# A change to a kernel

A Trainium2 kernel in raw Bass. Each change is traced through the code before it is run; then its result is given, and at the end why.

## The inputs

The reference program's inputs, by name, type and shape:

~~~text
x: float32 [64, 256, 256]
ctx_1024: float32 [64, 77, 256]
L0_xattn_wq: float32 [256, 1024]
L0_xattn_wk: float32 [256, 1024]
L0_xattn_wv: float32 [256, 1024]
L0_xattn_wo: float32 [1024, 256]
L0_xattn_norm_w: float32 [256]
L1_xattn_mq_w: float32 [16, 256, 16]
L1_xattn_mq_b: float32 [16, 16]
L1_xattn_mk_w: float32 [16, 256, 16]
L1_xattn_mk_b: float32 [16, 16]
L1_xattn_mv_w: float32 [16, 256, 16]
L1_xattn_mv_b: float32 [16, 16]
L1_xattn_m_proj_w: float32 [256, 256]
L1_xattn_m_proj_b: float32 [256]
L1_xattn_cq_w: float32 [16, 256, 16]
L1_xattn_cq_b: float32 [16, 16]
L1_xattn_ck_w: float32 [16, 256, 16]
L1_xattn_ck_b: float32 [16, 16]
L1_xattn_cv_w: float32 [16, 256, 16]
L1_xattn_cv_b: float32 [16, 16]
L1_xattn_c_proj_w: float32 [256, 256]
L1_xattn_c_proj_b: float32 [256]
L1_xattn_f_w1: float32 [256, 1024]
L1_xattn_f_b1: float32 [1024]
L1_xattn_f_w2: float32 [1024, 256]
L1_xattn_f_b2: float32 [256]
L1_xattn_ln1_g: float32 [256]
L1_xattn_ln1_b: float32 [256]
L1_xattn_ln2_g: float32 [256]
L1_xattn_ln2_b: float32 [256]
L1_xattn_ln3_g: float32 [256]
L1_xattn_ln3_b: float32 [256]
~~~

## The kernel

This version passes the check below. Parts that the changes do not touch are left out, as marked.

~~~python
from contextlib import ExitStack
import concourse.bass as bass
from concourse import mybir
ALU = mybir.AluOpType
ACT = mybir.ActivationFunctionType
AX_X = mybir.AxisListType.X
AX_XY = mybir.AxisListType.XY
F32 = mybir.dt.float32
F32R = mybir.dt.float32r
BF16 = mybir.dt.bfloat16
P = 128
EPS_RMS = 1e-6
EPS_LN = 1e-5
MASKED = -1e30
RINGS = {"bank": 8, "split": 1, "chain": 1, "max": 1, "msplit": 1, "asplit": 1}
USES = {
# ... lines 17 to 38 stand in the diff
    for word in text.split():
        name, *numbers = word.rstrip("+-").split(".")
        step = (name, *map(int, numbers))
        order.append(step)
# ... lines 43 to 53 left out
        self.before, self.per_turn, self.turn = before, per_turn, turn
        self.at = {r: 0 for r in RINGS}
        self.of = {}
# ... lines 57 to 69 left out
        self.of[step] = taken
        return taken
def wait(eng, sem, value):
    if not (isinstance(value, int) and value < 1):
        eng.wait_ge(sem, value)
def decoder(nc, x, ctx, w, out):
    NB, T, C = x.shape
    S = ctx.shape[1]
    H = 16
    KT = C // P
    TT = T // P
    D0 = w["wq0"].shape[1] // H
    D1 = C // H
    M0 = H * D0 // P
    MF = w["f1"].shape[1] // P
    assert (T, C, S, D0, D1) == (256, 256, 77, 64, 16)
    def part(*stages):
# ... lines 87 to 89 left out
    before = {r: [0] * n for r, n in RINGS.items()}
# ... lines 91 to 94 left out
        before = {r: [a + count * b for a, b in zip(before[r], uses[r])] for r in RINGS}
    with ExitStack() as stack:
        def sb(name, shape, dt=F32):
            return stack.enter_context(nc.sbuf_tensor(name, shape, dt))
        def sem(name):
            return stack.enter_context(nc.semaphore(name))
# ... lines 101 to 103 left out
        for n in split_names:
            rows, cols = w[n].shape
            wh[n] = sb("hi_" + n, [P, rows // P, cols], F32R)
            wl[n] = sb("lo_" + n, [P, rows // P, cols], F32R)
        wk0 = sb("wk0", [P, KT, H * D0])
        wo0 = sb("wo0", [P, M0, C])
        wf2 = sb("wf2", [P, MF, C])
# ... lines 111 to 120 stand in the diff
        row = sb("row", [P, 3, C])
        head_of32, head_of64 = sb("head_of32", [P, H], F32R), sb("head_of64", [P, H], F32R)
        sum_pick = sb("sum_pick", [P, 4, 32])
# ... lines 124 to 141 stand in the diff
        vc = sb("vc", [P, H // 2, 3 * D1])
        x1 = sb("x1", [P, TT, C])
        xr = sb("xr", [P, TT, C])
        xs = sb("xs", [P, TT, C])
        z = sb("z", [P, TT, C])
        zTh, zTl = sb("zTh", [P, KT, T], F32R), sb("zTl", [P, KT, T], F32R)
        q1T = sb("q1T", [P, KT, T])
        k1bd = sb("k1bd", [P, KT, 2, T])
        v1 = sb("v1", [P, TT, H // 2, 3 * D1])
        at = z
        y = xr
        negmax = [sb(f"negmax{i}", [P, TT, H]) for i in range(2)]
        mparts = [sb(f"mparts{i}", [P, TT, 4, 2, H], F32R) for i in range(2)]
        maxT = [sb(f"maxT{i}", [P, T], F32R) for i in range(2)]
        probs0 = sb("probs0", [P, 8, 512])
        probs1 = sb("probs1", [P, 8, 512])
        hT = coT
        rsum0 = sb("rsum0", [P, T])
# ... lines 160 to 165 stand in the diff
        maxed = sem("maxed")
        hi_done = sem("hi_done")
        m_ready = sem("m_ready")
        pv_done, a_hi, a_lo = sem("pv_done"), sem("a_hi"), sem("a_lo")
# ... lines 170 to 177 stand in the diff
        xr_ready = sem("xr_ready")
        y_ready, y_stored = sem("y_ready"), sem("y_stored")
        w_in = [sem("w_in0"), sem("w_in1")]
        w_free = [sem("w_free0"), sem("w_free1")]
        w_hi, w_bias = sem("w_hi"), sem("w_bias")
        consts_in, consts_made, consts_ready = sem("consts_in"), sem("consts_made"), sem("consts_ready")
        bias_products, bias_read, setup_step = sem("bias_products"), sem("bias_read"), sem("setup_step")
        def bank(s):
            return ps[:, s, :]
        x_v = x.rearrange("b (t p) c -> b p t c", p=P)
        out_v = out.rearrange("b (t p) c -> b p t c", p=P)
        WEIGHTS = [("wq0", 0, None), ("wv0", None, None), ("f1", 3, 2),
# ... lines 190 to 192 left out
        def staged(i):
            rows, cols = w[WEIGHTS[i][0]].shape
            return stage_w[i % 2][:, 0:rows // P * cols].rearrange("p (k n) -> p k n", n=cols)
        def orders(eng, run):
            for order, before, uses, count, batch in turns:
                if batch is not None:
                    run(order, Counts(before, None, 0), batch)
                else:
                    with eng.Fori(0, NB - 2) as i:
                        run(order, Counts(before, uses, i), (i + 1, i, i + 2))
# ... lines 203 to 209 stand in the diff
        def split_tile(step):
            if step[0] == "ctx":
                return cTh[:], cTl[:], KT, S
            if step == ("turn", 0):
                return xTh[:], xTl[:], KT, T
            ts = slice(step[2] * P, step[2] * P + P)
            return zTh[:, :, ts], zTl[:, :, ts], KT, P
# ... lines 217 to 223 stand in the diff
                if n in ("wk0", "ck", "wo0", "f2"):
                    src = src.rearrange("(k p) n -> p k n", p=P)
                sp.dma_start(tile, src).then_inc(consts_in, 16)
            sp.dma_start(row[:, :, :], w["rows"].unsqueeze(0).to_broadcast([P, 3, C])).then_inc(consts_in, 16)
            for i, (n, _g, _s) in enumerate(WEIGHTS):
                if i >= 2:
                    sp.wait_ge(w_free[i % 2], i // 2)
# ... lines 231 to 253 stand in the diff
            sp.wait_ge(y_stored, 16 * NB + 16)
        @block.gpsimd
        def _(pool):
            nc.gpsimd.memset(ident[:], 0.0).then_inc(consts_made, 1)
            nc.gpsimd.memset(causal[:], 0.0).then_inc(consts_made, 1)
            nc.gpsimd.memset(minus_half[:], -0.5).then_inc(consts_made, 1)
            nc.gpsimd.memset(sum_pick[:], 0.0).then_inc(consts_made, 1)
# ... lines 261 to 270 stand in the diff
                                    pattern=[[-1, P]], channel_multiplier=1).then_inc(consts_made, 1)
            for i in range(4):
# ... lines 273 to 279 stand in the diff
                nc.gpsimd.tensor_tensor(rstd[:, stage, ts], veps[:, stage, ts], minus_half[:, ts],
                                        ALU.pow).then_inc(rstd_ready[stage], 1)
            def run(order, c, batch):
                for step in order:
                    b, u, n = batch[stage_of(step)], c.next(step), step[0]
                    if n == "rms":
                        inverse_root(0, b + 1, slice(0, TT))
# ... lines 287 to 293 left out
                    elif n == "norm" and step[1] == 1:
                        t = step[2]
                        pool.wait_ge(norm_ready[1], b * 6 + t + 1)
                        nc.gpsimd.tensor_tensor(x1[:, t, :], x1[:, t, :], row[:, 0, :], ALU.add).then_inc(xr_ready, 1)
# ... lines 298 to 304 left out
        def _(act):
            def copy(o, i):
                return nc.scalar.copy(o, i)
            def landed(u, j=0):
                s, v, _ = u["bank"][j]
                act.wait_ge(full[s], v)
                return s
            def value_columns(dst, src, s):
# ... lines 313 to 315 left out
                ins.then_inc(free[s], 1)
            def pair_keys(dst, s, width, which):
                for m in range(KT):
                    for e in range(2):
                        ins = nc.scalar.activation(dst[:, m, e, :], bank(s)[:, m * width:(m + 1) * width], ACT.Identity,
                                                   bias=kbias[:, which, m, e:e + 1], scale=parity[:, e:e + 1])
                ins.then_inc(free[s], 1)
            def run(order, c, batch):
                for step in order:
                    b, u, n = batch[stage_of(step)], c.next(step), step[0]
                    if n in ("turn", "ctx"):
                        hi, _, rows, cols = split_tile(step)
                        s = landed(u)
                        copy(hi, bank(s)[:, 0:rows * cols].rearrange("p (a b) -> p a b", b=cols)).then_inc(hi_done, 1)
                    elif n == "q0":
                        s = landed(u)
                        copy(q0T[:, 2 * step[1]:2 * step[1] + 2, :],
# ... lines 333 to 340 stand in the diff
                    elif n == "cv":
                        s = landed(u)
                        value_columns(vc[0:S, :, :], bank(s)[0:S, 0:C], s)
                    elif n == "v1":
                        s = landed(u)
                        value_columns(v1[:, :, :, :].rearrange("p t g d -> p (t g) d"), bank(s), s)
                    elif n == "mt":
# ... lines 348 to 359 stand in the diff
                            s = landed(u, r)
                            nc.scalar.activation(probs_slot(step, r), bank(s), ACT.Exp).then_inc(free[s], 1)
                    elif n == "pv0":
                        s = landed(u)
                        i = step[1]
                        copy(coT[:, 2 * i:2 * i + 2, :], bank(s).rearrange("p (a b) -> p a b", b=T)).then_inc(free[s], 1)
                    elif n == "pv":
                        (s, v, _), = u["bank"]
                        m = step[2]
                        act.wait_ge(free[s], v)
                        copy(zTh[:, m, :], at[:, m, :]).then_inc(a_hi, 1)
                    elif n == "q1":
                        s = landed(u)
                        for m in range(KT):
                            ins = nc.scalar.activation(q1T[:, m, :], bank(s)[:, m * T:(m + 1) * T], ACT.Identity,
                                                       bias=qbias[:, step[1] - 1, m:m + 1], scale=float(D1) ** -0.5)
                        ins.then_inc(free[s], 1)
# ... lines 377 to 380 left out
                    elif n == "h":
                        s = landed(u)
                        for m in range(2):
                            ins = nc.scalar.activation(hT[:, 2 * step[1] + m, :], bank(s)[:, m * T:(m + 1) * T], ACT.Relu,
                                                       bias=bias_h[:, 2 * step[1] + m:2 * step[1] + m + 1])
                        ins.then_inc(free[s], 1)
# ... lines 387 to 389 left out
        def _(dve):
            steps = [0]
            def done(ins):
                steps[0] += 1
# ... lines 394 to 400 stand in the diff
            rows_of = ident[:, :].rearrange("p (g a h) -> p h g a", a=2, h=H)
            done(nc.vector.tensor_reduce(z[:, 0, 0:H], rows_of, AX_XY, ALU.add))
            done(nc.vector.tensor_copy(head_of32[:], z[:, 0, 0:H]))
            done(nc.vector.tensor_reduce(z[:, 0, 0:H], rows_of[:, :, ::2], AX_XY, ALU.add))
            done(nc.vector.tensor_copy(head_of64[:], z[:, 0, 0:H]))
            for i in range(4):
                one_row = ident[:, :].rearrange("p (c j) -> p c j", c=4)[:, :, i:i + 1].to_broadcast([P, 4, D0])
                done(nc.vector.tensor_copy(head_rows[:, 4 * i:4 * i + 4, :], one_row))
            for i, (n, g, s) in enumerate(WEIGHTS):
                dve.wait_ge(w_in[i % 2], 16 * (i // 2 + 1))
                src = staged(i)
                for k in range(src.shape[1]):
                    if g is None:
                        nc.vector.tensor_copy(wh[n][:, k, :], src[:, k, :]).then_inc(w_hi, 1)
                    else:
                        nc.vector.tensor_scalar(wh[n][:, k, :], src[:, k, :], gain[:, g, k:k + 1], None,
                                                ALU.mult).then_inc(w_hi, 1)
# ... lines 418 to 424 left out
                if s is not None:
                    dve.wait_ge(bias_products, sum(1 for m in WEIGHTS[:i + 1] if m[2] is not None))
                    cols = src.shape[2] // P
                    dst = bias_h[:, :] if n == "f1" else bias[:, BIAS[n], :]
                    done(nc.vector.tensor_tensor(dst, ps[:, 0, 0:cols], dst, ALU.add))
                    dve.sem_inc(bias_read, 1)
                if n == "cv":
# ... lines 432 to 435 left out
                    dve.sem_inc(bias_read, 1)
# ... lines 437 to 446 left out
            dve.sem_inc(pv_done, 4)
            dve.sem_inc(consts_ready, 3)
            def link(u, j, ins):
                _, v, _ = u["chain"][j]
                ins.then_inc(chain, 1)
                dve.wait_ge(chain, v)
            def statistics(u, src, stage, eps, tiles=range(TT)):
# ... lines 454 to 456 left out
                dve.sem_inc(aggregating, 1)
# ... lines 458 to 478 left out
            def low_part(u, j, hi, lo, a, b, rows=P):
# ... lines 480 to 482 left out
                nc.vector.tensor_tensor(lo, src, hi, ALU.subtract).then_inc(free[s], 1)
            def maxima(u, j, dst, heads, width):
                s, v, _ = u["bank"][j]
                dve.wait_ge(full[s], v)
                nc.vector.tensor_reduce(dst, bank(s)[:, 0:heads * width].rearrange("p (h k) -> p h k", h=heads),
                                        AX_X, ALU.max, negate=True).then_inc(maxed, 1)
                dve.wait_ge(maxed, u["max"][j][2])
                dve.sem_inc(free[s], 1)
            def run(order, c, batch):
                for step in order:
# ... lines 493 to 496 left out
                    elif n == "stat":
                        k, t = step[1:]
                        (s, v, _), = c.of[("wo", t) if k == 1 else ("proj", k - 1, t)]["bank"]
                        dve.wait_ge(free[s], v)
# ... lines 501 to 508 left out
                    elif n in ("turn", "ctx"):
                        hi, lo, rows, cols = split_tile(step)
                        if n == "ctx":
                            (s, v, _), = u["bank"]
                            dve.wait_ge(full[s], v)
                            dve.sem_inc(c_used, 1)
                            dve.wait_ge(hi_done, u["split"][0][2])
                            nc.vector.tensor_copy(cT[:], bank(s)[:, 0:KT * S].rearrange("p (k c) -> p k c", k=KT))
                        if step == ("turn", 0):
                            dve.wait_ge(hi_done, u["split"][0][2])
# ... lines 519 to 529 stand in the diff
                    elif n == "qsB":
                        m = step[1]
                        for r in range(4):
                            maxima(u, r, negmax[1][:, 1, 8 * m + 2 * r:8 * m + 2 * r + 2], 2, T)
                    elif n == "mt":
# ... lines 535 to 539 left out
                    elif n == "sum0":
                        (s, v, _), = u["bank"]
                        dve.wait_ge(full[s], v)
                        link(u, 0, nc.vector.reciprocal(rsum0[:], bank(s)[:, 0:T]))
                        link(u, 1, nc.vector.tensor_copy(rsum0h[:], rsum0[:]))
# ... lines 545 to 568 stand in the diff
                        dve.wait_ge(pv_done, b * 4 + 4 + 2 * (k - 1) + m + 1)
                        dve.sem_inc(full[s], 1)
                        link(u, 0, nc.vector.reciprocal(rsum0[:], bank(s)[:, T:2 * T]))
                        link(u, 1, nc.vector.tensor_tensor(at[:, m, :], bank(s)[:, 0:T], rsum0[:], ALU.mult))
                        dve.sem_inc(free[s], 1)
                    elif n == "proj":
                        k, t = step[1:]
                        (s, v, _), = u["bank"]
                        dve.wait_ge(full[s], v)
# ... lines 578 to 583 stand in the diff
                        dve.wait_ge(full[s], v)
                        dve.wait_ge(xr_ready, b * 6 + 5 + t)
                        nc.vector.tensor_tensor(y[:, t, :], bank(s)[:, 0:C], xr[:, t, :],
                                                ALU.add).then_inc(y_ready, 1)
                        dve.wait_ge(y_ready, b * 2 + t + 1)
                        dve.sem_inc(free[s], 1)
            dve.sem_inc(y_stored, 16)
            orders(dve, run)
        @block.tensor
        def _(pe):
# ... lines 594 to 616 left out
            def take_bank(u, j=0):
                s, v, _ = u["bank"][j]
                wait(pe, free[s], v - 1)
                return s
            def landed(c, u, *steps):
                last = {}
                for step in sorted((st for st in steps if st in c.of), key=lambda st: c.of[st]["place"]):
                    for s, v, _ in c.of[step]["bank"]:
                        last[s] = v
                for s, v in last.items():
                    if s not in [x[0] for x in u["bank"]]:
                        pe.wait_ge(free[s], v)
# ... lines 629 to 639 left out
            def columns_product(u, name, m0, th, tl):
# ... lines 641 to 646 left out
                ins.then_inc(full[s], 1)
            def rows_product(u, name, tiles):
# ... lines 649 to 654 left out
                ins.then_inc(full[s], 1)
            def plain_rows_product(u, weight, src, kt, t):
# ... lines 657 to 660 left out
                ins.then_inc(full[s], 1)
            def run(order, c, batch):
                for step in order:
                    b, u, n = batch[stage_of(step)], c.next(step), step[0]
                    if n == "turn":
# ... lines 666 to 674 left out
                        ins.then_inc(full[s], 1)
                    elif n == "ctx":
# ... lines 677 to 681 left out
                        ins.then_inc(full[s], 1)
# ... lines 683 to 685 left out
                    elif n in ("k0", "ck"):
# ... lines 687 to 694 left out
                        ins.then_inc(full[s], 1)
                    elif n in ("v0", "cv"):
                        landed(c, u, ("ctx",))
                        s = take_bank(u)
                        name, cols = ("wv0", slice(512 * step[1], 512 * step[1] + 512)) if n == "v0" else ("cv", slice(0, C))
                        for k in range(KT):
                            ins = three(bank(s)[0:S, 0:cols.stop - cols.start], cTh[:, k, :], cTl[:, k, :],
# ... lines 702 to 737 stand in the diff
                            pe.matmul(diagonal, identb[:], causal[:].unsqueeze(1).to_broadcast([P, heads, P]),
                                      start=False, stop=True, skip_group_check=True).then_inc(full[s], 1)
                    elif n == "mt":
                        s = take_bank(u)
                        w = int(step[1] > 0)
                        pe.wait_ge(m_ready, u["msplit"][0][2])
                        for t in range(TT):
                            ins = pe.transpose(bank(s)[:, t * P:(t + 1) * P], mparts[w][:, t, :, :, :]
# ... lines 746 to 774 stand in the diff
                        heads = [(m, e) for m in ms for e in range(2)]
                        cols = 512 // len(heads)
# ... lines 777 to 832 stand in the diff
                                    rows = slice(32 * r, 32 * r + 32)
                                    h = 8 * m + 2 * r + e
                                    if k == 1:
                                        p = probs_slot(("skA", m), r)[:, e * T:(e + 1) * T]
                                        lhs = v1[:, 0, h // 2, D1 * e:D1 * e + 32] if stationary is None else ones_of[:, e, :]
# ... lines 838 to 842 left out
                            for e in range(2 if k == 1 else 0):
                                for r in range(4):
                                    rows = slice(32 * r, 32 * r + 32)
                                    h = 8 * m + 2 * r + e
                                    p = probs_slot(("skB",), r)[:, (2 * m + e) * P:(2 * m + e + 1) * P]
                                    lhs = v1[:, 1, h // 2, D1 * e:D1 * e + 32] if stationary is None else ones_of[:, e, :]
                                    ins = pe.matmul(bank(s)[rows, cols + P:cols + T], lhs, p, start=False, stop=(e == 1),
# ... lines 850 to 856 stand in the diff
                        columns_product(u, "mq" if step[1] == 1 else "cq", 0, zTh, zTl)
                    elif n == "k1":
                        landed(c, u, ("turn", 1, 0), ("turn", 1, 1))
                        columns_product(u, "mk", 0, zTh, zTl)
                    elif n == "v1":
                        landed(c, u, ("turn", 1, 0), ("turn", 1, 1))
                        rows_product(u, "mv", range(TT))
                    elif n == "proj":
                        k, t = step[1:]
                        pe.wait_ge(a_lo, c.of[("pv", k, 1)]["asplit"][0][2])
# ... lines 867 to 877 left out
def kernel(**inputs):
# ... lines 879 to 882 left out
    heads = lambda a: np.ascontiguousarray(a.transpose(1, 0, 2).reshape(a.shape[1], -1))
    cols = lambda *vs: np.ascontiguousarray(
# ... lines 885 to 906 left out
~~~

## The check

Each version is built for the chip and then run in the instruction-level simulator with its race detector on. The run must end, and the outputs must be finite and agree with the reference within bounds. A version can fail by a data race, a semaphore race, a deadlock, NaN or inf, wrong values, a read of memory that it has not written, or a refusal by the build. The simulator fills memory that was never written with NaN and refuses most reads of bytes that still belong to an earlier tile. The race detector takes semaphore waits and drains, with what follows from them, as order. Queue order serves between TensorE's matmuls and transposes, except in the row-tile case below; on another engine it does not order a compute instruction's write after an earlier compute instruction's read, whatever the distance. It also counts as data races, when nothing orders them, two engines on one PSUM bank and 32-partition quadrant, reads included; two matmuls from different row tiles of one tiling mode into one bank and quadrant; and two Pool instructions in which different Q7 cores both read or both write the same 16 partitions, the cores being counted from each operand's start partition. A wait on an engine's compute instruction covers its earlier compute instructions. Most reads of SBUF or PSUM bytes last written under another tensor's name are refused, padding included.

## Change 1, to the kernel above

~~~diff
--- before.py
+++ after.py
@@ -17,22 +17,21 @@
     "stat": {"chain": 2}, "rms": {"chain": 3}, "norm": {}, "turn": {"bank": 1, "split": 1},
     "q0": {"bank": 1}, "k0": {"bank": 1}, "v0": {"bank": 1}, "ctx": {"bank": 1, "split": 1},
     "qs0": {"bank": 1, "max": 1}, "mt": {"bank": 1, "chain": 1, "msplit": 1},
-    "sk0": {"bank": 1}, "sum0": {"bank": 1, "chain": 3}, "pv0": {"bank": 1}, "rb": {"bank": 1}, "wo": {"bank": 1},
+    "sk0": {"bank": 2}, "sum0": {"bank": 1, "chain": 3}, "pv0": {"bank": 1}, "rb": {"bank": 2}, "wo": {"bank": 1},
     "ck": {"bank": 1}, "cv": {"bank": 1}, "q1": {"bank": 1}, "k1": {"bank": 1}, "v1": {"bank": 1},
-    "qsA": {"bank": 4, "max": 4}, "qsB": {"bank": 4, "max": 4}, "qs2": {"bank": 1, "max": 1},
-    "skA": {"bank": 4}, "skB": {"bank": 4}, "sk2": {"bank": 1},
+    "qsA": {"bank": 4, "max": 4}, "qsB": {"bank": 4, "max": 4}, "qs2": {"bank": 4, "max": 4},
+    "skA": {"bank": 4}, "skB": {"bank": 4}, "sk2": {"bank": 4},
     "pv": {"bank": 1, "chain": 2, "asplit": 1}, "proj": {"bank": 1},
     "h": {"bank": 1}, "f2": {"bank": 1},
 }
 LOOP_ORDER_TEXT = """
-    turn.1.1 turn.1.0 rms+ q0.1- k1 q1.1 norm.0+ v1 qsB.1 qsB.0 q0.2- qsA k0.0- k0.1- mt.1 turn.0+ skA.0
-    skB qs0.0.0.0- qs0.1.1.0- qs0.1.1.1- qs0.1.0.0- qs0.0.1.1- qs0.1.0.1- pv.1.0 qs0.0.0.1- qs0.0.1.0-
-    skA.1 v0.1- v0.0- mt.0- pv.1.1 sk0.1.3- sk0.0.2- sk0.1.1- sk0.0.3- sk0.1.0- sk0.0.0- proj.1.0
-    stat.2.0 proj.1.1 sk0.0.1- stat.2.1 norm.2.0 norm.2.1 sk0.1.2- q0.0+ turn.2.0 turn.2.1 sum0- q1.2
-    qs2.0.2 qs2.0.1 qs2.1.0 qs2.1.3 qs2.0.0 qs2.0.3 qs2.1.2 qs2.1.1 pv0.3- pv0.0- pv0.1- pv0.2- mt.2
-    rb.0- sk2.0.0 sk2.0.3 sk2.0.2 sk2.0.1 sk2.1.3 sk2.1.2 sk2.1.0 sk2.1.1 rb.2- rb.3- rb.1- pv.2.0 pv.2.1
-    wo.0- ck- proj.2.0 stat.3.0 proj.2.1 stat.3.1 norm.3.0 norm.3.1 wo.1- turn.3.1 turn.3.0 q0.3+ h.2
-    stat.1.0- norm.1.0- h.0 h.3 h.1 stat.1.1- cv- norm.1.1- ctx+ f2.0 f2.1
+turn.1.0 turn.1.1 q1.1 k1 v1 qsA qsB.0 qsB.1 mt.1 skA.0 skB pv.1.0 skA.1 pv.1.1 proj.1.0 proj.1.1 stat.2.0 stat.2.1 norm.2.0 norm.2.1 turn.2.0 turn.2.1 q1.2
+qs0.0.0- qs0.0.1- qs0.0.2- qs0.0.3- qs0.1.0- qs0.1.1- qs0.1.2- qs0.1.3- mt.0-
+sk0.0- sk0.1- sk0.2- sk0.3- sum0- pv0.0- pv0.1- pv0.2- pv0.3- rb.0- rb.1- wo.0- wo.1-
+qs2.0 qs2.1 mt.2 sk2.0 pv.2.0 sk2.1 pv.2.1 proj.2.0 proj.2.1 stat.3.0 stat.3.1 norm.3.0 norm.3.1 turn.3.0 turn.3.1 h.0 h.1 h.2 h.3 f2.0 f2.1
+ck- cv-
+rms+ norm.0+ turn.0+ ctx+ q0.0+ q0.1+ q0.2+ q0.3+ k0.0+ k0.1+ v0.0+ v0.1+
+stat.1.0- stat.1.1- norm.1.0- norm.1.1-
 """
 def steps(text):
     order, stages = [], {}
@@ -111,10 +110,10 @@
         wck = sb("wck", [P, KT, C])
         ident = sb("ident", [P, P])
         identb = sb("identb", [P, P], BF16)
-        causal, causalT = sb("causal", [P, P], BF16), sb("causalT", [P, P], BF16)
-        parity = sb("parity", [P, 2])
-        minus_half = sb("minus_half", [P, 2])
-        bias = sb("bias", [P, 6, KT])
+        causal = sb("causal", [P, P], BF16)
+        small = sb("small", [P, 16])
+        parity, minus_half, msq = small[:, 0:2], small[:, 2:4], small[:, 4:6]
+        veps, rstd = (small[:, a:a + 4].rearrange("p (s t) -> p s t", t=TT) for a in (6, 10))
         bias_h = sb("bias_h", [P, MF])
         qbias = sb("qbias", [P, 2, KT])
         kbias = sb("kbias", [P, 2, KT, 2])
@@ -124,18 +123,14 @@
         head_rows = sb("head_rows", [P, H, D0], F32R)
         ones_of = sb("ones_of", [P, 2, 32])
         xin = sb("xin", [P, TT, C])
-        xres = sb("xres", [P, TT, C])
         cin = sb("cin", [P, C])
         stats = sb("stats", [P, 2, TT, 6])
         mv = sb("mv", [P, 2, TT, 2])
-        msq = sb("msq", [P, TT])
-        veps = sb("veps", [P, 2, TT])
-        rstd = sb("rstd", [P, 2, TT])
         xTh, xTl = sb("xTh", [P, KT, T], F32R), sb("xTl", [P, KT, T], F32R)
         cT = sb("cT", [P, KT, S])
         cTh, cTl = sb("cTh", [P, KT, S], F32R), sb("cTl", [P, KT, S], F32R)
         q0T = sb("q0T", [P, M0, T])
-        k0T = sb("k0T", [P, M0, S])
+        k0bd = sb("k0bd", [P, M0, 2, S])
         v0 = sb("v0", [P, H * D0])
         coT = sb("coT", [P, M0, T])
         kcbd = sb("kcbd", [P, KT, 2, S])
@@ -160,6 +155,7 @@
         rsum0h, rsum0l = sb("rsum0h", [P, T], F32R), sb("rsum0l", [P, T], F32R)
         gain = probs0[:, 0, 0:4 * KT].rearrange("p (g k) -> p g k", k=KT)
         shift = probs0[:, 1, 0:3 * KT].rearrange("p (g k) -> p g k", k=KT)
+        bias = probs0[:, 2, 0:6 * KT].rearrange("p (g k) -> p g k", k=KT)
         stage_w = [probs1[:, 4 * i:4 * i + 4, :].rearrange("p a b -> p (a b)") for i in range(2)]
         full = [sem(f"full{i}") for i in range(RINGS["bank"])]
         free = [sem(f"free{i}") for i in range(RINGS["bank"])]
@@ -170,8 +166,7 @@
         aggregating = sem("aggregating")
         chain = sem("chain")
         x_in, xres_in, c_in = sem("x_in"), sem("xres_in"), sem("c_in")
-        x_used = sem("x_used")
-        xres_used, c_used = sem("xres_used"), sem("c_used")
+        x_used, x1_used, c_used = sem("x_used"), sem("x1_used"), sem("c_used")
         stat_ready = [sem("stat_ready0"), sem("stat_ready1")]
         rstd_ready = [sem("rstd_ready0"), sem("rstd_ready1")]
         norm_ready = [sem("norm_ready0"), sem("norm_ready1")]
@@ -203,7 +198,7 @@
         def probs_slot(step, r):
             n = step[0]
             if n == "sk0":
-                return probs0[:, 4 * step[1] + step[2], :]
+                return probs0[:, 4 * r + step[1], :]
             return probs1[:, (4 if n == "skB" or n == "sk2" and step[1] == 0 else 0) + r, :]
         def products_before(step, b):
             return b * 4 + 4 + (2 if step[0] == "sk2" else int(step == ("skA", 1)))
@@ -217,7 +212,7 @@
         block = stack.enter_context(nc.Block())
         @block.sync
         def _(sp):
-            small = [(gain, "gains"), (shift, "shifts"), (bias[:], "biases"), (bias_h[:], "f1b"), (wk0[:], "wk0"),
+            small = [(gain, "gains"), (shift, "shifts"), (bias, "biases"), (bias_h[:], "f1b"), (wk0[:], "wk0"),
                      (wck[:], "ck"), (wo0[:], "wo0"), (wf2[:], "f2")]
             for tile, n in small:
                 src = w[n]
@@ -231,23 +226,23 @@
                     sp.wait_ge(w_bias, i - 1)
                 sp.dma_start(staged(i), w[n].rearrange("(k p) n -> p k n", p=P)).then_inc(w_in[i % 2], 16)
             sp.dma_start(xin[:], x_v[0]).then_inc(x_in, 16)
-            sp.dma_start(xres[:], x_v[0]).then_inc(xres_in, 16)
+            sp.dma_start(x1[:], x_v[0]).then_inc(xres_in, 16)
             sp.dma_start(cin[0:S, :], ctx[0]).then_inc(c_in, 16)
             sp.wait_ge(c_used, 1)
             sp.dma_start(cin[0:S, :], ctx[1]).then_inc(c_in, 16)
             sp.wait_ge(x_used, 1)
             sp.dma_start(xin[:], x_v[1]).then_inc(x_in, 16)
-            sp.wait_ge(xres_used, 1)
-            sp.dma_start(xres[:], x_v[1]).then_inc(xres_in, 16)
             with sp.Fori(2, NB) as b:
                 sp.wait_ge(c_used, b)
                 sp.dma_start(cin[0:S, :], ctx[bass.ds(b, 1)].rearrange("a s c -> (a s) c")).then_inc(c_in, 16)
                 sp.wait_ge(x_used, b)
                 sp.dma_start(xin[:], x_v[bass.ds(b, 1)].rearrange("a p t c -> (a p) t c")).then_inc(x_in, 16)
-                sp.wait_ge(xres_used, b)
-                sp.dma_start(xres[:], x_v[bass.ds(b, 1)].rearrange("a p t c -> (a p) t c")).then_inc(xres_in, 16)
+                sp.wait_ge(x1_used, b - 1)
+                sp.dma_start(x1[:], x_v[bass.ds(b - 1, 1)].rearrange("a p t c -> (a p) t c")).then_inc(xres_in, 16)
                 sp.wait_ge(y_ready, b * 2 - 2)
                 sp.dma_start(out_v[bass.ds(b - 2, 1)].rearrange("a p t c -> (a p) t c"), y[:]).then_inc(y_stored, 16)
+            sp.wait_ge(x1_used, NB - 1)
+            sp.dma_start(x1[:], x_v[NB - 1]).then_inc(xres_in, 16)
             for b in range(NB - 2, NB):
                 sp.wait_ge(y_ready, b * 2 + 2)
                 sp.dma_start(out_v[b], y[:]).then_inc(y_stored, 16)
@@ -261,10 +256,8 @@
             nc.gpsimd.memset(ones_of[:], 0.0).then_inc(consts_made, 1)
             nc.gpsimd.memset(vc[:], 0.0).then_inc(consts_made, 1)
             nc.gpsimd.memset(v1[:], 0.0).then_inc(consts_made, 1)
-            nc.gpsimd.memset(causalT[:], 0.0).then_inc(consts_made, 1)
+            nc.gpsimd.memset(k0bd[:], 0.0).then_inc(consts_made, 1)
             pool.wait_ge(consts_made, 8)
-            nc.gpsimd.affine_select(out=causalT[:], in_=causalT[:], compare_op=ALU.is_ge, fill=MASKED, base=0,
-                                    pattern=[[1, P]], channel_multiplier=-1).then_inc(consts_made, 1)
             nc.gpsimd.affine_select(out=ident[:], in_=ident[:], compare_op=ALU.not_equal, fill=1.0, base=0,
                                     pattern=[[-1, P]], channel_multiplier=1).then_inc(consts_made, 1)
             nc.gpsimd.affine_select(out=causal[:], in_=causal[:], compare_op=ALU.is_ge, fill=MASKED, base=0,
@@ -273,7 +266,7 @@
                 nc.gpsimd.memset(sum_pick[:, i, :].rearrange("p (j i) -> p j i", i=4)[:, :, i], 1.0).then_inc(consts_made, 1)
             for e in range(2):
                 nc.gpsimd.memset(ones_of[:, e, D1 * e:D1 * e + D1], 1.0).then_inc(consts_made, 1)
-            pool.wait_ge(consts_made, 17)
+            pool.wait_ge(consts_made, 16)
             nc.gpsimd.tensor_copy(identb[:], ident[:]).then_inc(consts_made, 1)
             def inverse_root(stage, ready, ts):
                 pool.wait_ge(stat_ready[stage], ready)
@@ -333,8 +326,11 @@
                              bank(s).rearrange("p (a b) -> p a b", b=T)).then_inc(free[s], 1)
                     elif n == "k0":
                         s = landed(u)
-                        copy(k0T[:, 4 * step[1]:4 * step[1] + 4, :],
-                             bank(s)[:, 0:4 * S].rearrange("p (a b) -> p a b", b=S)).then_inc(free[s], 1)
+                        for e in range(2):
+                            es = slice(D0 * e, D0 * e + D0)
+                            ins = copy(k0bd[es, 4 * step[1]:4 * step[1] + 4, e, :],
+                                       bank(s)[es, 0:4 * S].rearrange("p (a b) -> p a b", b=S))
+                        ins.then_inc(free[s], 1)
                     elif n == "v0":
                         s = landed(u)
                         copy(v0[0:S, 512 * step[1]:512 * step[1] + 512], bank(s)[0:S, :]).then_inc(free[s], 1)
@@ -348,12 +344,14 @@
                         s = landed(u)
                         copy(maxT[int(step[1] > 0)][:], bank(s)[:, 0:T]).then_inc(free[s], 1)
                     elif n == "sk0":
-                        s = landed(u)
-                        nc.scalar.activation(probs_slot(step, 0)[0:S], bank(s)[0:S, :], ACT.Exp).then_inc(free[s], 1)
+                        for e in range(2):
+                            s = landed(u, e)
+                            nc.scalar.activation(probs_slot(step, e)[0:S], bank(s)[0:S, :], ACT.Exp).then_inc(free[s], 1)
                     elif n == "sk2":
-                        s = landed(u)
                         act.wait_ge(pv_done, products_before(step, b))
-                        nc.scalar.activation(probs_slot(step, step[2])[0:S], bank(s)[0:S, :], ACT.Exp).then_inc(free[s], 1)
+                        for r in range(4):
+                            s = landed(u, r)
+                            nc.scalar.activation(probs_slot(step, r)[0:S], bank(s)[0:S, :], ACT.Exp).then_inc(free[s], 1)
                     elif n in ("skA", "skB"):
                         act.wait_ge(pv_done, products_before(step, b))
                         for r in range(4):
@@ -394,7 +392,7 @@
                 ins.then_inc(setup_step, 1)
                 dve.wait_ge(setup_step, steps[0])
             dve.wait_ge(consts_in, 16 * 9)
-            dve.wait_ge(consts_made, 18)
+            dve.wait_ge(consts_made, 17)
             evens = ident[:, :].rearrange("p (g e d) -> p e g d", e=2, d=D1)
             for e in range(2):
                 done(nc.vector.tensor_reduce(parity[:, e:e + 1], evens[:, e], AX_XY, ALU.add))
@@ -519,11 +517,11 @@
                             dve.sem_inc(x_used, 1)
                         low_part(u, 0, hi.bitcast(F32), lo, rows, cols)
                     elif n == "qs0":
-                        t, e, j = step[1:]
-                        maxima(u, 0, negmax[0][:, t, :].rearrange("p (m e) -> p e m", e=2)[:, e, 4 * j:4 * j + 4], 4, S)
+                        t, g = step[1:]
+                        maxima(u, 0, negmax[0][:, t, 4 * g:4 * g + 4], 4, S)
                     elif n == "qs2":
-                        t, r = step[1:]
-                        maxima(u, 0, negmax[1][:, t, :].rearrange("p (m r e) -> p r m e", m=KT, e=2)[:, r], 4, S)
+                        for r in range(4):
+                            maxima(u, r, negmax[1][:, step[1], :].rearrange("p (m r e) -> p r m e", m=KT, e=2)[:, r], 4, S)
                     elif n == "qsA":
                         for r in range(4):
                             maxima(u, r, negmax[1][:, 0, :].rearrange("p (m r e) -> p r m e", m=KT, e=2)[:, r], 4, P)
@@ -545,24 +543,24 @@
                         link(u, 2, nc.vector.tensor_tensor(rsum0l[:], rsum0[:], rsum0h[:].bitcast(F32), ALU.subtract))
                         dve.sem_inc(free[s], 1)
                     elif n == "rb":
-                        (s, v, _), = u["bank"]
                         i = step[1]
-                        dve.wait_ge(full[s], v)
-                        if ("pv0", i) in c.of:
-                            (ps_, pv_, _), = c.of[("pv0", i)]["bank"]
-                            dve.wait_ge(free[ps_], pv_)
-                        nc.vector.tensor_tensor(coT[:, 2 * i:2 * i + 2, :], bank(s).rearrange("p (a b) -> p a b", b=T),
-                                                coT[:, 2 * i:2 * i + 2, :], ALU.mult).then_inc(free[s], 1)
+                        for j, (s, v, _) in enumerate(u["bank"]):
+                            dve.wait_ge(full[s], v)
+                            if j == 0:
+                                for pv0 in (("pv0", 2 * i), ("pv0", 2 * i + 1)):
+                                    if pv0 in c.of:
+                                        (s0, v0_, _), = c.of[pv0]["bank"]
+                                        dve.wait_ge(free[s0], v0_)
+                            two = coT[:, 4 * i + j:4 * i + 4:2, :]
+                            nc.vector.tensor_tensor(two, bank(s).rearrange("p (a b) -> p a b", b=T), two,
+                                                    ALU.mult).then_inc(free[s], 1)
                     elif n == "wo":
                         (s, v, _), = u["bank"]
                         t = step[1]
                         dve.wait_ge(full[s], v)
                         dve.wait_ge(xres_in, b * 16 + 16)
-                        nc.vector.tensor_tensor(x1[:, t, :], bank(s)[:, 0:C], xres[:, t, :],
+                        nc.vector.tensor_tensor(x1[:, t, :], bank(s)[:, 0:C], x1[:, t, :],
                                                 ALU.add).then_inc(free[s], 1)
-                        if t == 1:
-                            dve.wait_ge(free[s], v)
-                            dve.sem_inc(xres_used, 1)
                     elif n == "pv":
                         k, m = step[1:]
                         (s, v, _), = u["bank"]
@@ -578,6 +576,11 @@
                         dve.wait_ge(xr_ready, b * 6 + 2 * k + t - 1)
                         nc.vector.tensor_tensor(xs[:, t, :], bank(s)[:, 0:C], (x1 if k == 1 else xr)[:, t, :],
                                                 ALU.add).then_inc(free[s], 1)
+                        if (k, t) == (1, 1):
+                            for tile in range(TT):
+                                (s, v, _), = c.of[("proj", 1, tile)]["bank"]
+                                dve.wait_ge(free[s], v)
+                            dve.sem_inc(x1_used, 1)
                     elif n == "f2":
                         (s, v, _), = u["bank"]
                         t = step[1]
@@ -702,36 +705,37 @@
                                         wh[name][:, k, cols], wl[name][:, k, cols], k == 0, k == KT - 1)
                         ins.then_inc(full[s], 1)
                     elif n == "qs0":
-                        t, e, j = step[1:]
+                        t, g = step[1:]
                         s = take_bank(u)
-                        landed(c, u, ("q0", 2 * j), ("q0", 2 * j + 1), ("k0", j))
-                        es = slice(D0 * e, D0 * e + D0)
-                        for i in range(4):
-                            m = 4 * j + i
-                            ins = pe.matmul(bank(s)[:, i * S:(i + 1) * S], q0T[es, m, t * P:(t + 1) * P], k0T[es, m, :],
-                                            start=True, stop=True)
+                        landed(c, u, ("q0", g), ("k0", g // 2))
+                        for j in range(2):
+                            m = 2 * g + j
+                            ins = pe.matmul(bank(s)[:, j * 2 * S:(j + 1) * 2 * S], q0T[:, m, t * P:(t + 1) * P],
+                                            k0bd[:, m, :, :], start=True, stop=True)
                         ins.then_inc(full[s], 1)
                     elif n == "qs2":
-                        t, r = step[1:]
-                        s = take_bank(u)
+                        t = step[1]
                         landed(c, u, ("q1", 2))
-                        rs = slice(32 * r, 32 * r + 32)
                         for m in range(KT):
-                            ins = pe.matmul(bank(s)[:, m * 2 * S:(m + 1) * 2 * S], q1T[rs, m, t * P:(t + 1) * P],
-                                            kcbd[rs, m, :, :], start=True, stop=True)
-                        ins.then_inc(full[s], 1)
+                            for r in range(4):
+                                s = take_bank(u, r) if m == 0 else u["bank"][r][0]
+                                rs = slice(32 * r, 32 * r + 32)
+                                ins = pe.matmul(bank(s)[:, m * 2 * S:(m + 1) * 2 * S], q1T[rs, m, t * P:(t + 1) * P],
+                                                kcbd[rs, m, :, :], start=True, stop=True)
+                                if m == KT - 1:
+                                    ins.then_inc(full[s], 1)
                     elif n in ("qsA", "qsB"):
                         landed(c, u, ("q1", 1), ("k1",))
-                        for r in range(4):
-                            s = take_bank(u, r)
-                            rs = slice(32 * r, 32 * r + 32)
-                            if n == "qsA":
-                                for m in range(KT):
+                        for m in range(KT) if n == "qsA" else step[1:2]:
+                            for r in range(4):
+                                s = take_bank(u, r) if n == "qsB" or m == 0 else u["bank"][r][0]
+                                rs = slice(32 * r, 32 * r + 32)
+                                if n == "qsA":
                                     pe.matmul(bank(s)[:, m * 2 * P:(m + 1) * 2 * P], q1T[rs, m, 0:P], k1bd[rs, m, :, 0:P],
                                               start=(m == 0), stop=False, skip_group_check=True)
-                            else:
-                                pe.matmul(bank(s), q1T[rs, step[1], P:2 * P], k1bd[rs, step[1], :, :], start=True,
-                                          stop=False, skip_group_check=True)
+                                else:
+                                    pe.matmul(bank(s), q1T[rs, m, P:2 * P], k1bd[rs, m, :, :], start=True,
+                                              stop=False, skip_group_check=True)
                         for s, _, _ in u["bank"]:
                             heads = 4 if n == "qsA" else 2
                             diagonal = bank(s).rearrange("p (h k) -> p h k", h=heads)[:, :, 512 // heads - P:]
@@ -746,29 +750,34 @@
                                                .rearrange("p g a h -> p (g a h)").bitcast(F32), ident[:])
                         ins.then_inc(full[s], 1)
                     elif n == "sk0":
-                        e, i = step[1:]
-                        s = take_bank(u)
+                        i = step[1]
                         landed(c, u, ("mt", 0))
-                        es = slice(D0 * e, D0 * e + D0)
                         for j in range(2):
                             m = 2 * i + j
-                            o = bank(s)[0:S, j * T:(j + 1) * T]
-                            pe.matmul(o, k0T[es, m, :], q0T[es, m, :], start=True, stop=False)
-                            ins = pe.matmul(o, head_of64[es, 2 * m + e:2 * m + e + 1].to_broadcast([D0, S]), maxT[0][es, :],
-                                            start=False, stop=True)
-                        ins.then_inc(full[s], 1)
+                            for e in range(2):
+                                s, es = take_bank(u, e) if j == 0 else u["bank"][e][0], slice(D0 * e, D0 * e + D0)
+                                pe.matmul(bank(s)[0:S, j * T:(j + 1) * T], k0bd[es, m, e, :], q0T[es, m, :], start=True, stop=False)
+                            for e in range(2):
+                                s, es = u["bank"][e][0], slice(D0 * e, D0 * e + D0)
+                                ins = pe.matmul(bank(s)[0:S, j * T:(j + 1) * T],
+                                                head_of64[es, 2 * m + e:2 * m + e + 1].to_broadcast([D0, S]), maxT[0][es, :],
+                                                start=False, stop=True)
+                                if j == 1:
+                                    ins.then_inc(full[s], 1)
                     elif n == "sk2":
-                        m, r = step[1:]
-                        s = take_bank(u)
+                        m = step[1]
                         landed(c, u, ("mt", 2))
-                        rs = slice(32 * r, 32 * r + 32)
                         for e in range(2):
-                            o = bank(s)[0:S, e * T:(e + 1) * T]
-                            h = 8 * m + 2 * r + e
-                            pe.matmul(o, kcbd[rs, m, e, :], q1T[rs, m, :], start=True, stop=False)
-                            ins = pe.matmul(o, head_of32[rs, h:h + 1].to_broadcast([32, S]), maxT[1][rs, :],
-                                            start=False, stop=True)
-                        ins.then_inc(full[s], 1)
+                            for r in range(4):
+                                s, rs = take_bank(u, r) if e == 0 else u["bank"][r][0], slice(32 * r, 32 * r + 32)
+                                pe.matmul(bank(s)[0:S, e * T:(e + 1) * T], kcbd[rs, m, e, :], q1T[rs, m, :], start=True, stop=False)
+                            for r in range(4):
+                                s, rs = u["bank"][r][0], slice(32 * r, 32 * r + 32)
+                                h = 8 * m + 2 * r + e
+                                ins = pe.matmul(bank(s)[0:S, e * T:(e + 1) * T], head_of32[rs, h:h + 1].to_broadcast([32, S]),
+                                                maxT[1][rs, :], start=False, stop=True)
+                                if e == 1:
+                                    ins.then_inc(full[s], 1)
                     elif n in ("skA", "skB"):
                         landed(c, u, ("mt", 1))
                         ks, qs, ms = (slice(0, P), slice(0, T), step[1:2]) if n == "skA" else (slice(P, T), slice(P, T), range(KT))
@@ -777,56 +786,60 @@
                         for r in range(4):
                             s = take_bank(u, r)
                             diagonal = bank(s).rearrange("p (h q) -> p h q", q=cols)[:, :, 0:P]
-                            pe.matmul(diagonal, identb[:], causalT[:].unsqueeze(1).to_broadcast([P, len(heads), P]),
+                            pe.matmul(diagonal, causal[:], identb[:].unsqueeze(1).to_broadcast([P, len(heads), P]),
                                       start=True, stop=False, skip_group_check=True)
-                        for r in range(4):
-                            s, rs = u["bank"][r][0], slice(32 * r, 32 * r + 32)
-                            for j, (m, e) in enumerate(heads):
-                                o = bank(s)[:, j * cols:(j + 1) * cols]
+                        for j, (m, e) in enumerate(heads):
+                            for r in range(4):
+                                s, rs = u["bank"][r][0], slice(32 * r, 32 * r + 32)
+                                pe.matmul(bank(s)[:, j * cols:(j + 1) * cols], k1bd[rs, m, e, ks], q1T[rs, m, qs], start=False,
+                                          stop=False, skip_group_check=True)
+                            for r in range(4):
+                                s, rs = u["bank"][r][0], slice(32 * r, 32 * r + 32)
                                 h = 8 * m + 2 * r + e
-                                pe.matmul(o, k1bd[rs, m, e, ks], q1T[rs, m, qs], start=False, stop=False, skip_group_check=True)
-                                ins = pe.matmul(o, head_of32[rs, h:h + 1].to_broadcast([32, P]), maxT[1][rs, qs],
-                                                start=False, stop=(j == len(heads) - 1), skip_group_check=True)
-                            ins.then_inc(full[s], 1)
+                                ins = pe.matmul(bank(s)[:, j * cols:(j + 1) * cols], head_of32[rs, h:h + 1].to_broadcast([32, P]),
+                                                maxT[1][rs, qs], start=False, stop=(j == len(heads) - 1), skip_group_check=True)
+                                if j == len(heads) - 1:
+                                    ins.then_inc(full[s], 1)
                     elif n == "sum0":
                         s = take_bank(u)
-                        landed(c, u, *[("sk0", e, i) for e in range(2) for i in range(4)])
+                        landed(c, u, *[("sk0", i) for i in range(4)])
                         for i in range(4):
                             for g in range(4):
                                 h = 4 * i + g
                                 m, e = h // 2, h % 2
                                 ins = pe.matmul(bank(s)[32 * g:32 * g + 32, 0:T], sum_pick[0:S, i, :],
-                                                probs_slot(("sk0", e, m // 2), 0)[0:S, m % 2 * T:(m % 2 + 1) * T],
+                                                probs_slot(("sk0", m // 2), e)[0:S, m % 2 * T:(m % 2 + 1) * T],
                                                 start=(i == 0), stop=(i == 3))
                         ins.then_inc(full[s], 1)
                     elif n == "pv0":
                         i = step[1]
                         s = take_bank(u)
-                        landed(c, u, ("sk0", 0, i), ("sk0", 1, i), ("v0", i // 2))
+                        landed(c, u, ("sk0", i), ("v0", i // 2))
                         for j in range(2):
                             for e in range(2):
                                 h = 4 * i + 2 * j + e
                                 ins = pe.matmul(bank(s)[D0 * e:D0 * e + D0, j * T:(j + 1) * T], v0[0:S, D0 * h:D0 * h + D0],
-                                                probs_slot(("sk0", e, i), 0)[0:S, j * T:(j + 1) * T], start=True, stop=True)
+                                                probs_slot(("sk0", i), e)[0:S, j * T:(j + 1) * T], start=True, stop=True)
                         ins.then_inc(full[s], 1)
                     elif n == "rb":
                         i = step[1]
-                        s = take_bank(u)
                         landed(c, u, ("sum0",))
-                        for j in range(2):
-                            h = 4 * i + 2 * j
-                            picks = head_rows[:, h:h + 2, :].rearrange("p e d -> p (e d)")
-                            o = bank(s)[:, j * T:(j + 1) * T]
-                            pe.matmul(o, picks, rsum0h[:], start=True, stop=False)
-                            ins = pe.matmul(o, picks, rsum0l[:], start=False, stop=True)
-                        ins.then_inc(full[s], 1)
+                        for k in range(2):
+                            for part in (rsum0h, rsum0l):
+                                for j in range(2):
+                                    s = take_bank(u, j) if k == 0 and part is rsum0h else u["bank"][j][0]
+                                    h, rs = 2 * (4 * i + 2 * k + j), slice(D0 * j, D0 * j + D0)
+                                    ins = pe.matmul(bank(s)[:, k * T:(k + 1) * T], head_rows[rs, h:h + 2, :].rearrange("p e d -> p (e d)"),
+                                                    part[rs, :], start=(part is rsum0h), stop=(part is rsum0l))
+                                    if k == 1 and part is rsum0l:
+                                        ins.then_inc(full[s], 1)
                     elif n == "pv":
                         k, m = step[1:]
                         s = take_bank(u)
                         if k == 1:
                             landed(c, u, ("skA", m), ("skB",), ("v1",))
                         else:
-                            landed(c, u, *[("sk2", m, r) for r in range(4)], ("cv",))
+                            landed(c, u, ("sk2", m), ("cv",))
                         for cols, stationary in ((0, None), (T, ones_of)):
                             for e in range(2):
                                 for r in range(4):
@@ -850,7 +863,7 @@
                                                     skip_group_check=True)
                         ins.then_inc(pv_done, 1)
                     elif n == "wo":
-                        landed(c, u, *[("rb", i) for i in range(4)])
+                        landed(c, u, ("rb", 0), ("rb", 1))
                         plain_rows_product(u, wo0, coT, M0, step[1])
                     elif n == "q1":
                         landed(c, u, ("turn", step[1], 0), ("turn", step[1], 1))
~~~

### Trace

1. Inventory, in the diff's order.
   - USES: `sk0` and `rb` take 2 banks, `qs2` and `sk2` take 4. The loop order is new.
   - `small` packs parity, minus_half, msq, veps, rstd. `causalT` and `xres` go. `k0T` becomes `k0bd` [P,8,2,77]. `bias` moves into `probs0[:,2]`.
   - Semaphore `x1_used` replaces `xres_used`. `probs_slot` for sk0 is `4*r + step[1]`.
   - SP loads x into `x1`. Pool zeroes `k0bd`; the consts counts become 16 and 17.
   - ACT: k0, sk0, sk2. DVE: qs0, qs2, rb, wo, proj. PE: qs0, qs2, qsA/B, sk0, sk2, skA/B, sum0, pv0, rb, pv, wo.

2. Space. Freed: xres 2048, causalT 256, msq 8, veps 16, rstd 16, parity 8, minus_half 8, bias 48, together 2408 bytes. Added: `k0bd` over `k0T` 4928-2464 = 2464, and small 64, together 2528. Net is +120 raw. If tensors are padded to 32 bytes, the freed sum is 2304+5*32+64 = 2528, so the net is zero. The total cannot be formed, but growth is negligible. `small` inside the sync function is a local list and does not disturb the decoder's tensor.

3. Setup counts. Eight memsets, then `pool.wait_ge(consts_made, 8)`; selects on ident and causal give 10, four sum_pick 14, two ones_of 16, which matches the wait at 16. identb gives 17, which matches DVE's 17. `k0bd` is therefore zeroed before `consts_ready`. ACT's and PE's waits on that are in lines left out, but parity and ident need the same wait.
   `bias` at `probs0[:,2]`, beside gain (slot 0) and shift (slot 1), is written and read in setup; the printed loop steps use qbias, kbias and bias_h only.

4. Order of x1. Does a load overwrite a tile in use? Batch 0 is loaded at the start (xres_in 16). SP trip b=2 waits `x1_used` 1 and loads batch 1; trip b waits b-1 and loads b-1; after the loop the wait is NB-1 and the load is NB-1. `x1_used` rises in proj.1.1, after DVE waits `free[s]` for both proj tiles, which covers their reads of x1. Pool's add into x1 precedes proj through `xr_ready` 6b+1+t. The load is thus ordered behind every access.
   Deadlock? In turn i, proj.1 of batch i stands before `wo-` of batch i+1, which waits xres_in 16(i+2). SP trip i+2 needs c_used and x_used i+2, met before that turn, then x1_used i+1, met inside it. The store waits y_ready 2i+2 and comes after the load. In turn NB-2 the last load follows x1_used NB-1. No cycle appears.

5. Cross-turn data. `landed` skips steps absent from `c.of`, and q0+, k0+, v0+ are all in the preceding turn. Steady state: qsA waits for q1.1 and k1 on ACT, later than v0.1, before qs0. The hard case is the prologue, where the `-` part begins with qs0.0.0. With the `+` part counted from bank 0: turn.0 bank 0, ctx 1, q0 2..5, k0 6 and 7, v0.0 0, v0.1 1. If the next turn restarts at bank 0 (`self.at` is zero per Counts), qs0.0.0 waits for v0.0's free, an ACT copy later than every q0 and k0 copy; qs0.0.1 then waits for v0.1. That closes it.

6. `landed` also skips banks in the step's own list, while sk0, qs2 and rb now take those banks one at a time. Could a first matmul run before a skipped producer? mt.0 is at bank x, sk0.0 at x+1,x+2: waited. sk0.3 includes x+8, which is x, but sk0.0 already waited. sum0 at x, rb.0 at x+5,x+6: waited; rb.1 includes x again, already waited. sk2.0 follows pv-free mt.2 at +1..+4: waited. q1.2 precedes qs2 by many ACT waits of PE (mt.0, sk0). qsA holds banks 5,6,7,0 with q1.1 and k1 in 2 and 3: waited. qsB.0 holds 1..4, covered by qsA. All close.

7. Row tiles and accumulation. sk0: bank e receives only rows es. qs2, sk2, qsA, skA: bank r receives only rows 32r, apart from the full-row mask matmul, another tiling mode. rb: bank j receives only rows 64j. As the Trainium skill's PSUM page says of trn2, a start clears bits for the whole bank on the 32-partition quadrants it writes; in sk0 the j=0 group is complete before j=1 starts, in sk2 e=0 before e=1, in rb k=0 before k=1. Other open groups are in other banks.

8. Values. qs0: columns j*154+e*77 are heads 4g+2j+e, matching `4 * g:4 * g + 4`. Block-diagonal zeros keep the pair apart.
   rb: head_rows row 32c+i is head 4i+c. For j=0, h=4(2i+k), c is 0 and 1, rows 0..63; for j=1, c is 2 and 3, rows 64..127. That equals `rs`. Columns k of bank j are m=4i+2k+j, matching `coT[:, 4 * i + j:4 * i + 4:2, :]`.
   Mask: `causal` stationary with identb moving gives causal[q,k] at [k,q], the former causalT.
   sum0 and pv0 read slot 4e+m//2, as ACT wrote it.

9. Semaphore totals. Each of the two or four banks gets one full increment (j==1, e==1, k==1, m==KT-1) and one free increment: per ACT activation, per maxima, per rb multiply. Waits agree with the ring.

10. Reused buffers. coT is written by pv0, scaled by rb after both pv0 frees, read by wo, and only then h writes hT: h's full follows wo on PE, which waited for rb. cT, kcbd and vc are rewritten by ctx+, ck-, cv- after the PE reads. sk2.0 writes probs1 slots 4..7 after pv_done 4b+6. norm.1- now follows turn.0+; its z was last read by turn.3, and DVE's turn.3 step has waited on ACT's copy of that result. xr_ready still counts norm.1, stat.2 and stat.3 per batch.

11. k0's two ACT copies read and write partitions 0..63 and 64..127; only the second increments, and it covers the first. Reads of banks touch written columns only: 308 for qs0 and qs2, 512 for sk0, sk2 and rb.

12. Weighing: no fault was met. The riskiest access is the DMA into `x1`, closed by `dve.sem_inc(x1_used, 1)` behind the free waits and by xres_in before wo. Remaining doubt lies in unprinted waits under the new order. A pass is expected.

Verdict before the run: it passes the check (chance of passing: 82 in 100).

### Result

The version passed the check.

## Why change 1 passed

A near version was refused by the build:

~~~text
AssertionError: ran out of SBUF while allocating tensor rsum0l (dt.float32r[128, 256]); need 1024B, have 960B (base=228384, top=229344)
  line 920, in kernel: decoder(nc, aps["x"], aps["ctx"], w, out)
  line 157, in decoder: rsum0h, rsum0l = sb("rsum0h", [P, T], F32R), sb("rsum0l", [P, T], F32R)
  line 97, in sb: return stack.enter_context(nc.sbuf_tensor(name, shape, dt))
~~~

From that version to this one:

~~~diff
--- before.py
+++ after.py
@@ -112,6 +112,7 @@
         identb = sb("identb", [P, P], BF16)
         causal = sb("causal", [P, P], BF16)
-        parity = sb("parity", [P, 2])
-        minus_half = sb("minus_half", [P, 2])
+        small = sb("small", [P, 16])
+        parity, minus_half, msq = small[:, 0:2], small[:, 2:4], small[:, 4:6]
+        veps, rstd = (small[:, a:a + 4].rearrange("p (s t) -> p s t", t=TT) for a in (6, 10))
         bias_h = sb("bias_h", [P, MF])
         qbias = sb("qbias", [P, 2, KT])
@@ -126,7 +127,4 @@
         stats = sb("stats", [P, 2, TT, 6])
         mv = sb("mv", [P, 2, TT, 2])
-        msq = sb("msq", [P, TT])
-        veps = sb("veps", [P, 2, TT])
-        rstd = sb("rstd", [P, 2, TT])
         xTh, xTl = sb("xTh", [P, KT, T], F32R), sb("xTl", [P, KT, T], F32R)
         cT = sb("cT", [P, KT, S])
~~~

The tightest place was SBUF space. The near version stopped at `rsum0l`: "need 1024B, have 960B", 64 bytes short. It differs only in holding `parity`, `minus_half`, `msq`, `veps` and `rstd` as five tensors; this version carves all five from `small = sb("small", [P, 16])`.

Raw sizes cannot explain the pass: the five hold 8+8+8+16+16 = 56 bytes per partition, and `small` holds 64. If each tensor takes a multiple of 32 bytes, the five cost 160, so packing saves 96. The shortage of 64 becomes 32 spare: base 228384-96 = 228288, plus 1024 gives 229312, under top=229344. The 32-byte step is inferred from these numbers; both printed addresses are multiples of 32. The limit itself comes from the message.

On the same reckoning the near version is 96 bytes larger than the kernel before the change. There, dropping `xres`, `causalT` and the `bias` tensor freed 2048+256+64 = 2368, against 2464 more for `k0bd` over `k0T`. Packing brings the net back to zero.

The other large risk, the DMA into `x1`, is held by the proj frees waited for before `dve.sem_inc(x1_used, 1)`, and by `dve.wait_ge(xres_in, b * 16 + 16)` before wo.

On a chip. No chip run of this version is shown, and a pass in the simulator leaves that open.

The trace in hindsight. The forecast was right. Step 2 decided the space question: its padded sum, 2304+5*32+64 = 2528 freed against 2528 added, recounts correctly, and so does the raw net of +120. It put the padding only as "If tensors are padded to 32 bytes"; the near version's message now supports that, and shows a margin so thin that a raw +120 would not have fitted. Step 12 named the `x1` DMA as the riskiest access and left space out of its weighing.

Step 3 (ACT's and PE's waits on `consts_ready`) and step 10 (the tile norm.0 writes) rested on left-out lines; this pass leaves no failure from them in the simulator.

To carry over. When a change to a nearly full SBUF trades big buffers and splits or packs tiny ones, add the sizes as the allocator reserves them: here five small tensors cost 160 bytes per partition on a 32-byte step, and one packed tensor 64.
